# A change to a kernel

A Trainium2 kernel in Tile for eight cores. Each change is traced through the code before it is run; then its result is given, and at the end why.

## The inputs

From the reference program:

~~~python
kernel_name = 'mk_prb_d1_jaxref_r8_a4035f'
~~~

The reference program's inputs, by name, type and shape, before any split over the cores:

~~~text
L0_attn_hidden_states: bfloat16 [16, 256, 128]
L0_attn_Wq: bfloat16 [128, 128]
L0_attn_bq: bfloat16 [128]
L0_attn_Wk: bfloat16 [128, 128]
L0_attn_bk: bfloat16 [128]
L0_attn_Wv: bfloat16 [128, 128]
L0_attn_bv: bfloat16 [128]
L0_ffn_norm1_w: bfloat16 [128]
L0_ffn_norm2_w: bfloat16 [128]
L0_ffn_Wq: bfloat16 [128, 128]
L0_ffn_Wdkv: bfloat16 [64, 128]
L0_ffn_Wuk: bfloat16 [128, 64]
L0_ffn_Wuv: bfloat16 [128, 64]
L0_ffn_Wo: bfloat16 [128, 128]
L0_ffn_ln_g: bfloat16 [64]
L0_ffn_ln_b: bfloat16 [64]
L0_ffn_gate_w: bfloat16 [4, 128]
L0_ffn_gate_b: bfloat16 [4]
L0_ffn_W1: bfloat16 [4, 512, 128]
L0_ffn_b1: bfloat16 [4, 512]
L0_ffn_W2: bfloat16 [4, 128, 512]
L0_ffn_b2: bfloat16 [4, 128]
~~~

## The kernel

This version passes the check below.

~~~python
import ml_dtypes
import numpy as np
from concourse import bass, mybir
from concourse.libnrt import (
    CoreAddress,
    get_dma_mask_from_physical,
    logical_to_physical_core_id,
)
F32 = mybir.dt.float32
BF16 = mybir.dt.bfloat16
ACT = mybir.ActivationFunctionType
ALU = mybir.AluOpType
AX = mybir.AxisListType
ENG = mybir.EngineType
SAFE = 70.0
def input_shard_spec():
    return {"L0_attn_hidden_states": (("core_a", "core_b", "hbm"), None, None)}
def _consts():
    p = np.arange(128)
    ident = np.eye(128)
    rot = np.zeros((128, 128))
    for h in range(16):
        for d in range(4):
            rot[8 * h + d + 4, 8 * h + d] = -1.0
            rot[8 * h + d, 8 * h + d + 4] = 1.0
    jm = np.zeros((128, 4))
    jm[p, (p // 8) % 4] = 1.0
    ho = np.zeros((128, 16))
    ho[p, p // 8] = 1.0
    a = np.concatenate([ident, rot, jm, ho, np.ones((128, 1))], axis=1)
    freq = 1.0 / 10000.0 ** ((p % 4) / 4.0)
    ang = freq[:, None] * np.arange(256)[None, :]
    avg = np.zeros((128, 128))
    avg[p, p // 2] = 0.25
    row0 = np.zeros((128, 128))
    row0[0] = 1.0
    b = np.concatenate([np.cos(ang), np.sin(ang), avg, row0], axis=1)
    key = np.arange(256)[None, None, :]
    qry = 2 * p[:, None, None] + np.arange(2)[None, :, None]
    c = np.where(key <= qry, 0.0, -1e30).reshape(128, 512)
    return [t.astype(ml_dtypes.bfloat16) for t in (a, b, c)]
def kernel(tc, ins, outs):
    nc = tc.nc
    I = {k.replace("L0_", ""): v for k, v in ins.items()}
    out = outs[0]
    x_in = I["attn_hidden_states"]
    ca_np, cb_np, cc_np = _consts()
    ca_d = nc.inline_tensor(ca_np)
    cb_d = nc.inline_tensor(cb_np)
    cc_d = nc.inline_tensor(cc_np)
    v, s, g_, t_ = nc.vector, nc.scalar, nc.gpsimd, nc.tensor
    with (
        tc.sbuf_pool(name="sb", bufs=1) as sb,
        tc.psum_pool(name="psS", bufs=2) as psS,
        tc.psum_pool(name="psO", bufs=1) as psO,
        tc.psum_pool(name="psA", bufs=3) as psA,
    ):
        def T(shape, dt, name):
            return sb.tile(shape, dt, name=name)
        def R(shape, dt, name, bufs=2):
            return sb.tile(shape, dt, name=name, tag=name, bufs=bufs)
        def PA(shape, dt=F32):
            return psA.tile(shape, dt, name="pa", tag="pa")
        def PO(shape=(128, 2, 16, 9)):
            return psO.tile(list(shape), F32, name="po", tag="po")
        def PSS(shape, dt=F32):
            return psS.tile(shape, dt, name="S", tag="S")
        x = T([128, 4, 128], BF16, "x")
        nc.sync.dma_start(
            out=x[:].rearrange("p (b a) d -> p b (a d)", a=2), in_=x_in.rearrange("b (p a) d -> p b (a d)", a=2)
        )
        ca = T([128, ca_np.shape[1]], BF16, "ca")
        s.dma_start(out=ca[:], in_=ca_d[:, :])
        ident, IR = ca[:, 0:128], ca[:, 0:256]
        jmask, hones, one1 = ca[:, 256:260], ca[:, 260:276], ca[:, 276:277]
        cols = T([128, 4], BF16, "cols")
        def column(eng, k, nm, n=128):
            eng.dma_start(out=cols[0:n, k : k + 1], in_=I[nm].rearrange("(p o) -> p o", o=1))
        column(nc.sync, 0, "ffn_norm1_w")
        wdkv = T([64, 128], BF16, "wdkv")
        nc.sync.dma_start(out=wdkv[:], in_=I["ffn_Wdkv"][:, :])
        wq_f = T([128, 128], BF16, "wq_f")
        s.dma_start(out=wq_f[:], in_=I["ffn_Wq"][:, :])
        mhalf = T([128, 4], F32, "mhalf")
        v.memset(mhalf[:], -0.5)
        warm = T([128, 1], F32, "warm")
        s.activation(warm[:], mhalf[:, 0:1], ACT.Exp)
        cb = T([128, cb_np.shape[1]], BF16, "cb")
        nc.sync.dma_start(out=cb[:], in_=cb_d[:, :])
        cs = cb[:, 0:512].rearrange("p (a t) -> p a t", a=2)
        avg, row0 = cb[:, 512:640], cb[:, 640:768]
        column(g_, 2, "ffn_ln_g", 64)
        column(g_, 3, "ffn_ln_b", 64)
        wukv = T([128, 2, 64], BF16, "wukv")
        nc.sync.dma_start(out=wukv[:, 0, :], in_=I["ffn_Wuk"][:, :])
        nc.sync.dma_start(out=wukv[:, 1, :], in_=I["ffn_Wuv"][:, :])
        wqkv = T([128, 384], BF16, "wqkv")
        brow = T([128, 384], BF16, "brow")
        v.memset(brow[:], 0.0)
        for k, c in enumerate("qkv"):
            nc.sync.dma_start(out=wqkv[:, 128 * k : 128 * k + 128], in_=I["attn_W" + c][:, :])
        for k, c in enumerate("qkv"):
            nc.sync.dma_start(out=brow[0:1, 128 * k : 128 * k + 128], in_=I["attn_b" + c].rearrange("(o p) -> o p", o=1))
        gw = T([4, 128], BF16, "gw")
        nc.sync.dma_start(out=gw[:], in_=I["ffn_gate_w"][:, :])
        column(nc.sync, 1, "ffn_norm2_w")
        wo = T([128, 128], BF16, "wo")
        nc.sync.dma_start(out=wo[:], in_=I["ffn_Wo"][:, :])
        w1T = T([128, 4, 512], BF16, "w1T")
        nc.sync.dma_start_transpose(out=w1T[:].rearrange("p e h -> p (e h)").unsqueeze(1), in_=I["ffn_W1"].rearrange("e h d -> (e h) d"))
        w2T = T([128, 4, 512], BF16, "w2T")
        nc.sync.dma_start_transpose(out=w2T[:], in_=I["ffn_W2"].rearrange("e d h -> (e d) h"))
        gb = T([128, 4], BF16, "gb")
        nc.sync.dma_start(out=gb[:], in_=I["ffn_gate_b"].rearrange("(o p) -> o p", o=1).to_broadcast([128, 4]))
        n2b = T([128, 128], BF16, "n2b")
        nc.sync.dma_start(out=n2b[:], in_=I["ffn_norm2_w"].rearrange("(o p) -> o p", o=1).to_broadcast([128, 128]))
        b1 = T([128, 512], BF16, "b1")
        v.memset(b1[:], 0.0)
        nc.sync.dma_start(out=b1[0:4, :], in_=I["ffn_b1"][:, :])
        b2 = T([128, 128], BF16, "b2")
        v.memset(b2[:], 0.0)
        nc.sync.dma_start(out=b2[0:4, :], in_=I["ffn_b2"][:, :])
        cm = T([128, 2, 256], BF16, "cm")
        nc.sync.dma_start(out=cm[:].rearrange("p a c -> p (a c)"), in_=cc_d[:, :])
        tie = T([128, 2, 4], F32, "tie")
        for e in range(4):
            v.memset(tie[:, :, e], 4.0 - e)
        vx = T([128, 4, 16, 9], BF16, "vx")
        g_.memset(vx[:], 1.0)
        oh16 = T([128, 2, 2, 128], BF16, "oh16")
        v.memset(oh16[:], 0.0)
        ones = T([128, 128], BF16, "ones")
        v.memset(ones[:], 1.0)
        P1z = [T([128, 2, 4, 256], BF16, f"P1z{n}") for n in range(4)]
        for n in range(4):
            if n < 2:
                v.memset(P1z[n][:, :, :, 0:128], 0.0)
        bad = T([128, 1], BF16, "bad")
        v.memset(bad[:], 0.0)
        colf = T([128, 4], F32, "colf")
        xn16 = T([128, 4, 128], BF16, "xn16")
        h116 = T([128, 4, 128], BF16, "h116")
        nmr = T([128, 4], F32, "nmr")
        hT = T([128, 512], BF16, "hT")
        xT = T([128, 512], BF16, "xT")
        xrT = T([128, 512], BF16, "xrT")
        mv = T([128, 4, 2], F32, "mv")
        ve = T([128, 2, 4], F32, "ve")
        rr = T([128, 2, 4], F32, "rr")
        rstd, rh = rr[:, 0, :], rr[:, 1, :]
        def ln_stats(b):
            s2 = slice(2 * b, 2 * b + 2)
            sts = []
            for i in (2 * b, 2 * b + 1):
                sts.append(R([128, 6], F32, "st", 4))
                v.bn_stats(sts[-1][:], x[:, i, :])
            for k, i in enumerate((2 * b, 2 * b + 1)):
                v.bn_aggr(mv[:, i, :], sts[k][:])
            v.tensor_scalar(ve[:, 1, s2], mv[:, s2, 1], 1.0 + 1e-6, 1e-11, ALU.mult, ALU.add)
            g_.tensor_tensor(rh[:, s2], ve[:, 1, s2], mhalf[:, 0:2], ALU.pow)
        def ln_rstd():
            v.tensor_scalar(ve[:, 0, :], mv[:, :, 1], 1e-5, None, ALU.add)
            g_.tensor_tensor(rstd, ve[:, 0, :], mhalf[:], ALU.pow)
        def ln_h(b):
            pt = PA([128, 256], BF16)
            for k, i in enumerate((2 * b, 2 * b + 1)):
                v.tensor_scalar(h116[:, i, :], x[:, i, :], mv[:, i, 0:1], rh[:, i : i + 1], ALU.subtract, ALU.mult)
                t_.transpose(pt[:, 128 * k : 128 * k + 128], h116[:, i, :], ident)
            dst = hT[:, 256 * b : 256 * b + 256].rearrange("p (c a) -> p a c", a=2)
            src = pt[:].rearrange("p (a c) -> p a c", a=2)
            s.copy(dst, src)
        wqT = T([128, 256], BF16, "wqT")
        wdT = T([128, 64], BF16, "wdT")
        wkvT = T([64, 384], BF16, "wkvT")
        def mla_weights_q():
            p = PA([128, 64])
            t_.matmul(p[:], wdkv[:], ident[0:64, 0:64], start=True, stop=True)
            s.activation(wdT[:], p[:], ACT.Copy, scale=colf[:, 0:1])
            p = PA([128, 256])
            t_.matmul(p[:], wq_f[:], IR, start=True, stop=True)
            s.activation(wqT[:], p[:], ACT.Copy, scale=colf[:, 0:1])
        def mla_weights_kv():
            p = PA([64, 384])
            t_.matmul(p[:, 0:256], wukv[:, 0, :], IR, start=True, stop=True)
            t_.matmul(p[:, 256:384], wukv[:, 1, :], ident, start=True, stop=True)
            s.copy(wkvT[:], p[:])
        qT = T([128, 4, 512], BF16, "qT")
        qra = T([128, 512], BF16, "qra")
        kT = T([128, 512], BF16, "kT")
        latT = T([64, 512], BF16, "latT")
        lat = T([128, 4, 64], BF16, "lat")
        mvl = T([128, 4, 2], F32, "mvl")
        rl = T([128, 4], F32, "rl")
        jmf = T([128, 4], F32, "jmf")
        pzs, pqs, pts, pvs, pks, pxs = {}, {}, {}, {}, {}, {}
        def mla_z(b):
            s2 = slice(2 * b, 2 * b + 2)
            pz = pzs[b] = PO([128, 2, 64]) if b == 0 else PSS([128, 2, 64])
            for k in range(2):
                i = 2 * b + k
                t_.matmul(pz[:, k, :], hT[:, 128 * i : 128 * i + 128], wdT[:], start=True, stop=True)
        def mla_zstats(b):
            s2 = slice(2 * b, 2 * b + 2)
            pz = pzs[b]
            sts = [R([128, 6], F32, "st", 4) for k in range(2)]
            for k in range(2):
                v.bn_stats(sts[k][:], pz[:, k, :])
            for k in range(2):
                v.bn_aggr(mvl[:, 2 * b + k, :], sts[k][:])
            tm2 = R([128, 2], F32, "tm2")
            v.tensor_scalar(tm2[:], mvl[:, s2, 1], 1e-5, None, ALU.add)
            g_.tensor_tensor(rl[:, s2], tm2[:], mhalf[:, 0:2], ALU.pow)
        def mla_q(b):
            sl = slice(256 * b, 256 * b + 256)
            pq = PSS([128, 2, 256])
            for k in range(2):
                t_.matmul(pq[:, k, :], wqT[:, 128 * k : 128 * k + 128], hT[:, sl], start=True, stop=True)
            pqs[b] = pq
        def mla_qrope(b):
            sl = slice(256 * b, 256 * b + 256)
            qc = R([128, 2, 256], BF16, "qc")
            v.tensor_tensor(qc[:], pqs[b][:], cs, ALU.mult)
            v.tensor_tensor(qra[:, sl], qc[:, 0, :], qc[:, 1, :], ALU.add)
        def mla_qmask(b):
            sl = slice(256 * b, 256 * b + 256)
            for j in range(4):
                v.tensor_scalar(qT[:, j, sl], qra[:, sl], jmask[:, j : j + 1], None, ALU.mult)
        def mla_lat(b):
            sl = slice(256 * b, 256 * b + 256)
            pt = PA([64, 2, 128], BF16)
            for k in range(2):
                i = 2 * b + k
                v.tensor_scalar(lat[:, i, :], pzs[b][:, k, :], mvl[:, i, 0:1], rl[:, i : i + 1], ALU.subtract, ALU.mult)
                t_.transpose(pt[:, k, :], lat[:, i, :], ident)
            pts[b] = pt
        def mla_latT(b):
            sl = slice(256 * b, 256 * b + 256)
            pt = pts[b]
            s.activation(latT[:, sl], pt[:].rearrange("p a c -> p (a c)"), ACT.Identity, bias=colf[0:64, 3:4], scale=colf[0:64, 2:3])
        def mla_kv(b):
            s2 = slice(2 * b, 2 * b + 2)
            sl = slice(256 * b, 256 * b + 256)
            pk = PA([128, 2, 256])
            for k in range(2):
                t_.matmul(pk[:, k, :], wkvT[:, 128 * k : 128 * k + 128], latT[:, sl], start=True, stop=True)
            pv = PA([128, 2, 128])
            for k in range(2):
                i = 2 * b + k
                t_.matmul(pv[:, k, :], latT[:, 128 * i : 128 * i + 128], wkvT[:, 256:384], start=True, stop=True)
            pks[b], pvs[b] = pk, pv
        def mla_krope(b):
            sl = slice(256 * b, 256 * b + 256)
            kc = R([128, 2, 256], BF16, "qc")
            v.tensor_tensor(kc[:], pks[b][:], cs, ALU.mult)
            v.tensor_tensor(kT[:, sl], kc[:, 0, :], kc[:, 1, :], ALU.add)
        def mla_v(b):
            s2 = slice(2 * b, 2 * b + 2)
            pv = pvs[b]
            s.copy(
                vx[:, s2, :, 0:8].rearrange("p a h d -> p (a h) d"),
                pv[:].rearrange("p a (h d) -> p (a h) d", d=8),
            )
        sqk = T([128, 2, 512], BF16, "sqk")
        mqk = T([16, 2], F32, "mqk")
        flag = T([1, 1], mybir.dt.int32, "flag")
        def bound_square(n):
            src = (qra, kT)[n]
            g_.tensor_tensor(sqk[:, n, :], src[:], src[:], ALU.mult)
        def bound_max(n):
            p = PA([16, 512])
            t_.matmul(p[:], hones, sqk[:, n, :], start=True, stop=True)
            v.tensor_reduce(mqk[:, n : n + 1], p[:], AX.X, ALU.max)
        def bound_flag():
            ok = T([16, 1], F32, "ok")
            v.tensor_tensor(ok[:], mqk[:, 0:1], mqk[:, 1:2], ALU.mult)
            v.tensor_scalar(ok[:], ok[:], 8.0 * SAFE ** 2, None, ALU.is_lt)
            v.tensor_scalar(bad[0:16, :], ok[:], -1.0, 1.0, ALU.mult, ALU.add)
            p = PA([1, 1])
            t_.matmul(p[:], bad[:], one1, start=True, stop=True)
            v.tensor_copy(flag[:], p[:])
        attn = T([128, 4, 128], BF16, "attn")
        scale = float(8.0 ** -0.5)
        def normalise(b, po):
            rs = R([128, 2, 16], F32, "rs")
            v.reciprocal(rs[:], po[:, :, :, 8])
            v.tensor_tensor(
                attn[:, 2 * b : 2 * b + 2, :].rearrange("p a (h d) -> p (a h) d", d=8),
                po[:, :, :, 0:8].rearrange("p a h d -> p (a h) d"),
                rs[:].rearrange("p a h -> p (a h)").unsqueeze(2).to_broadcast([128, 32, 8]),
                ALU.mult,
            )
        def att_scores(b, n):
            c0 = 256 * b
            gp, r = n % 2, n // 2
            S = PSS([128, 2, 512])
            for gi in range(2):
                g = 2 * gp + gi
                rows = slice(32 * g, 32 * g + 32)
                if r == 0:
                    lhs, rhs = kT[rows, c0 + 128 : c0 + 256], qT[rows, :, c0 + 128 : c0 + 256]
                else:
                    lhs, rhs = kT[rows, c0 : c0 + 128], qT[rows, 2 * r - 2 : 2 * r, c0 : c0 + 256]
                t_.matmul(S[:, gi, :], lhs, rhs, start=True, stop=True, tile_position=(32 * g, 0))
            return S
        masks = []
        def att_exp(b, n, S):
            gp, r = n % 2, n // 2
            if r == 0:
                P = P1z[2 * b + gp][:].rearrange("p g j q -> p (g j) q")[:, :, 128:256]
                s.activation(P, S[:].rearrange("p g (j q) -> p (g j) q", j=4), ACT.Exp, scale=scale)
                masks.append(g_.affine_select(P, P, pattern=[[0, 8], [1, 128]], compare_op=ALU.is_ge, fill=0.0, base=0, channel_multiplier=-1))
                return None
            P = R([128, 4, 256], BF16, "P0", 4)
            s.activation(P[:].rearrange("p j q -> p (j q)"), S[:].rearrange("p g c -> p (g c)"), ACT.Exp, scale=scale)
            g_.affine_select(
                P[:, :, 0:128], P[:, :, 0:128], pattern=[[0, 4], [1, 128]],
                compare_op=ALU.is_ge, fill=0.0, base=0, channel_multiplier=-1,
            )
            return P
        def att_pv(b, n, P, po):
            gp, r = n % 2, n // 2
            for gi in range(2):
                for jj in range(2):
                    j = 2 * r - 2 + jj
                    h = 4 * (2 * gp + gi) + j
                    for k in range(2):
                        t_.matmul(po[:, k, h, :], P1z[2 * b + gp][:, gi, j, k::2], vx[:, 2 * b + 1, h, :], start=True, stop=False)
                        t_.matmul(po[:, k, h, :], P[:, 2 * gi + jj, k::2], vx[:, 2 * b, h, :], start=False, stop=True)
        def attention_max(b):
            po = PO()
            for k in range(2):
                for g in range(4):
                    rows = slice(32 * g, 32 * g + 32)
                    sc = R([128, 4, 256], F32, "sc", 1)
                    for hh in range(2):
                        S = PSS([128, 2, 256])
                        for jj in range(2):
                            t_.matmul(
                                S[:, jj, :], qT[rows, 2 * hh + jj, 256 * b + k : 256 * b + 256 : 2], kT[rows, 256 * b : 256 * b + 256],
                                start=True, stop=True, tile_position=(32 * g, 0),
                            )
                        v.scalar_tensor_tensor(
                            sc[:, 2 * hh : 2 * hh + 2], S[:], scale, cm[:, k, :].unsqueeze(1).to_broadcast([128, 2, 256]), ALU.mult, ALU.add
                        )
                    mx = R([128, 4], F32, "mx", 1)
                    v.tensor_reduce(mx[:], sc[:], AX.X, ALU.max)
                    v.tensor_tensor(sc[:], sc[:], mx[:].unsqueeze(2).to_broadcast([128, 4, 256]), ALU.subtract)
                    pe = R([128, 4, 256], BF16, "pe", 1)
                    s.activation(pe[:], sc[:], ACT.Exp)
                    pp = PA([128, 4, 2, 128], BF16)
                    for j in range(4):
                        for c in range(2):
                            t_.transpose(pp[:, j, c, :], pe[:, j, 128 * c : 128 * c + 128], ident)
                    peT = R([128, 4, 2, 128], BF16, "peT", 1)
                    v.tensor_copy(peT[:], pp[:])
                    for j in range(4):
                        h = 4 * g + j
                        for c in range(2):
                            t_.matmul(po[:, k, h, :], peT[:, j, c, :], vx[:, 2 * b + c, h, :], start=(c == 0), stop=(c == 1))
            normalise(b, po)
        eq = T([128, 4, 128], BF16, "eq")
        kn = T([128, 4, 128], BF16, "kn")
        kv = T([128, 4, 128], BF16, "kv")
        qeT = T([128, 512], BF16, "qeT")
        nmx = T([128, 4, 2], F32, "nmx")
        sm = T([128, 4, 2], F32, "sm")
        rsm = T([128, 4, 2], F32, "rsm")
        base = T([128, 4, 128], F32, "base")
        pls = {}
        def lm_x(b):
            pt = PA([128, 2, 128], BF16)
            for k in range(2):
                i = 2 * b + k
                s.activation(xn16[:, i, :], x[:, i, :], ACT.Identity, bias=nmr[:, i : i + 1], scale=rstd[:, i : i + 1])
                t_.transpose(pt[:, k, :], xn16[:, i, :], ident)
            pxs[b] = pt
        def lm_xT(b):
            pt = pxs[b]
            s.copy(xT[:, 256 * b : 256 * b + 256], pt[:].rearrange("p a c -> p (a c)"))
        def lm_proj(i):
            pl = pls[i] = PA([128, 384])
            t_.matmul(pl[:], xT[:, 128 * i : 128 * i + 128], wqkv[:], start=True, stop=False)
            t_.matmul(pl[:], row0, brow[:], start=False, stop=True)
        def lm_max(i):
            pl = pls[i]
            v.tensor_reduce(nmx[:, i, :], pl[:, 0:256].rearrange("p (a c) -> p a c", a=2), AX.X, ALU.max, negate=True)
        def lm_exp(i):
            pl = pls[i]
            s.activation(eq[:, i, :], pl[:, 0:128], ACT.Exp, bias=nmx[:, i, 0:1], accum_out=sm[:, i, 0:1])
            s.activation(kn[:, i, :], pl[:, 128:256], ACT.Exp, bias=nmx[:, i, 1:2], accum_out=sm[:, i, 1:2])
        def lm_kn(i):
            pl = pls[i]
            v.reciprocal(rsm[:, i, :], sm[:, i, :])
            v.tensor_scalar(kn[:, i, :], kn[:, i, :], rsm[:, i, 1:2], None, ALU.mult)
            v.tensor_tensor(kv[:, i, :], kn[:, i, :], pl[:, 256:384], ALU.mult)
        def landmark_b(b):
            pt = PA([128, 2, 128], BF16)
            for k in range(2):
                t_.transpose(pt[:, k, :], eq[:, 2 * b + k, :], ident)
            v.tensor_copy(qeT[:, 256 * b : 256 * b + 256], pt[:].rearrange("p a c -> p (a c)"))
            pm = PA([128, 128])
            for k in range(2):
                t_.matmul(pm[:], avg, kn[:, 2 * b + k, :], start=(k == 0), stop=(k == 1))
            klm = R([128, 128], BF16, "klm")
            v.tensor_copy(klm[:], pm[:])
            yield
            pmg = PA([128, 2, 128])
            for k in range(2):
                t_.matmul(pmg[:, 1, :], kn[:, 2 * b + k, :], kv[:, 2 * b + k, :], start=(k == 0), stop=(k == 1))
            t_.matmul(pmg[:, 0, :], klm[:], klm[:], start=True, stop=True)
            mg = R([128, 2, 128], BF16, "mg")
            v.tensor_copy(mg[:], pmg[:])
            yield
            pg = PA([128, 128])
            t_.matmul(pg[:], mg[:, 0, :], mg[:, 1, :], start=True, stop=True)
            MG = R([128, 128], BF16, "MG")
            v.tensor_copy(MG[:], pg[:])
            yield
            pl2 = PA([128, 2, 128])
            for k in range(2):
                i = 2 * b + k
                t_.matmul(pl2[:, k, :], qeT[:, 128 * i : 128 * i + 128], MG[:], start=True, stop=True)
            for k in range(2):
                i = 2 * b + k
                v.scalar_tensor_tensor(base[:, i, :], pl2[:, k, :], rsm[:, i, 0:1], x[:, i, :], ALU.mult, ALU.add)
            yield
        woX = T([128, 136], BF16, "woX")
        gwf = T([128, 4], F32, "gwf")
        gw16 = T([128, 8], BF16, "gw16")
        wgf = T([128, 4], F32, "wgf")
        sgw = T([128, 4], F32, "sgw")
        lgx = T([128, 4, 4], F32, "lgx")
        def hi_lo(dst, src):
            v.tensor_copy(dst[:, 0:4], src)
            v.tensor_tensor(dst[:, 4:8], src, dst[:, 0:4], ALU.subtract)
        def gate_weights():
            v.tensor_copy(colf[:, 1:2], cols[:, 1:2])
            p = PA([128, 4])
            t_.matmul(p[:], gw[:], ident[0:4, 0:4], start=True, stop=True)
            v.tensor_scalar(gwf[:], p[:], colf[:, 1:2], None, ALU.mult)
            hi_lo(gw16, gwf[:])
            p = PA([128, 128], BF16)
            t_.transpose(p[:], wo[:], ident)
            v.tensor_copy(woX[:, 0:128], p[:])
            yield
            p = PA([128, 2, 2, 4])
            t_.matmul(p[:, 0].rearrange("p a c -> p (a c)"), wo[:], gw16[:], start=True, stop=True)
            t_.matmul(p[:, 1].rearrange("p a c -> p (a c)"), ones[:], gw16[:], start=True, stop=True)
            pc = R([128, 2, 2, 4], F32, "pc")
            v.tensor_copy(pc[:], p[:])
            v.tensor_tensor(wgf[:], pc[:, 0, 0, :], pc[:, 0, 1, :], ALU.add)
            v.tensor_tensor(sgw[:], pc[:, 1, 0, :], pc[:, 1, 1, :], ALU.add)
            hi_lo(woX[:, 128:136], wgf[:])
            p = PA([128, 4, 128], BF16)
            for i in range(4):
                t_.transpose(p[:, i, :], x[:, i, :], ident)
            v.tensor_copy(xrT[:], p[:].rearrange("p a c -> p (a c)"))
            yield
            p = PA([128, 4, 2, 4])
            for i in range(4):
                t_.matmul(p[:, i].rearrange("p a c -> p (a c)"), xrT[:, 128 * i : 128 * i + 128], gw16[:], start=True, stop=True)
            lt = R([128, 4, 2, 4], F32, "lt")
            v.tensor_copy(lt[:], p[:])
            v.tensor_tensor(lgx[:], lt[:, :, 0, :], lt[:, :, 1, :], ALU.add)
            v.tensor_tensor(
                lt[:, :, 0, :], mv[:, :, 0].unsqueeze(2).to_broadcast([128, 4, 4]),
                sgw[:].unsqueeze(1).to_broadcast([128, 4, 4]), ALU.mult,
            )
            v.tensor_tensor(lgx[:], lgx[:], lt[:, :, 0, :], ALU.subtract)
            v.tensor_tensor(lgx[:], lgx[:], rstd.unsqueeze(2).to_broadcast([128, 4, 4]), ALU.mult)
            yield
        bs2 = T([128, 4, 128], F32, "bs2")
        osb = T([128, 4, 128], BF16, "osb")
        attnT = T([128, 512], BF16, "attnT")
        def tail(b):
            s2 = slice(2 * b, 2 * b + 2)
            pt = PA([128, 2, 128], BF16)
            for k in range(2):
                t_.transpose(pt[:, k, :], attn[:, 2 * b + k, :], ident)
            v.tensor_copy(attnT[:, 256 * b : 256 * b + 256], pt[:].rearrange("p a c -> p (a c)"))
            pw = PA([128, 2, 136]) if b == 0 else PO((128, 2, 136))
            t_.matmul(pw[:, :, 0:128], ident, xn16[:, s2, :], start=True, stop=False)
            yield
            for k in range(2):
                i = 2 * b + k
                t_.matmul(pw[:, k, 0:128], attnT[:, 128 * i : 128 * i + 128], woX[:, 0:128], start=False, stop=False)
                t_.matmul(pw[:, k, 128:136], attnT[:, 128 * i : 128 * i + 128], woX[:, 128:136], start=False, stop=(k == 1))
            ss = R([128, 2], F32, "ss")
            for k in range(2):
                sq = R([128, 128], F32, "sq", 4)
                s.activation(sq[:], pw[:, k, 0:128], ACT.Square, scale=float(128.0 ** -0.5), accum_out=ss[:, k : k + 1])
            lg = R([128, 2, 4], F32, "lg")
            v.tensor_tensor(lg[:], pw[:, :, 128:132], lgx[:, s2, :], ALU.add)
            v.tensor_tensor(lg[:], pw[:, :, 132:136], lg[:], ALU.add)
            yield
            r2 = R([128, 2], F32, "r2")
            v.tensor_scalar(ss[:], ss[:], 1e-6, None, ALU.add)
            g_.tensor_tensor(r2[:], ss[:], mhalf[:, 0:2], ALU.pow)
            yield
            lm = R([128, 2], F32, "lm")
            for k in range(2):
                v.scalar_tensor_tensor(lg[:, k, :], lg[:, k, :], r2[:, k : k + 1], gb[:], ALU.mult, ALU.add)
            x2r = R([128, 2, 128], BF16, "x2r")
            v.tensor_reduce(lm[:], lg[:], AX.X, ALU.max)
            v.scalar_tensor_tensor(x2r[:, 0, :], pw[:, 0, 0:128], r2[:, 0:1], n2b[:], ALU.mult, ALU.mult)
            for k in range(2):
                v.scalar_tensor_tensor(lg[:, k, :], lg[:, k, :], lm[:, k : k + 1], tie[:, k, :], ALU.is_ge, ALU.mult)
            lt = R([128, 2], F32, "lt2")
            v.tensor_reduce(lt[:], lg[:], AX.X, ALU.max)
            v.scalar_tensor_tensor(x2r[:, 1, :], pw[:, 1, 0:128], r2[:, 1:2], n2b[:], ALU.mult, ALU.mult)
            oh = R([128, 2, 4], F32, "oh")
            v.tensor_tensor(oh[:], lg[:], lt[:].unsqueeze(2).to_broadcast([128, 2, 4]), ALU.is_equal)
            v.tensor_tensor(oh16[:, b, :, 0:4], lg[:], lt[:].unsqueeze(2).to_broadcast([128, 2, 4]), ALU.is_equal)
            yield
            xmT = R([128, 4, 2, 128], BF16, "xmT")
            for k in range(2):
                xm = R([128, 4, 128], BF16, "xm", 4)
                pxm = PA([128, 4, 128], BF16)
                for e in range(4):
                    if k == 0 or b == 0:
                        v.tensor_scalar(xm[:, e, :], x2r[:, k, :], oh[:, k, e : e + 1], None, ALU.mult)
                    else:
                        s.activation(xm[:, e, :], x2r[:, k, :], ACT.Copy, scale=oh[:, k, e : e + 1])
                    t_.transpose(pxm[:, e, :], xm[:, e, :], ident)
                v.tensor_copy(xmT[:, :, k, :], pxm[:])
                yield
            po = PA([128, 2, 128], BF16)
            for k in range(2):
                t_.transpose(po[:, k, :], oh16[:, b, k, :], ident)
            ohT = R([128, 256], BF16, "ohT")
            s.copy(ohT[:], po[:].rearrange("p a c -> p (a c)"))
            for k in range(2):
                t_.matmul(pw[:, k, 0:128], ohT[:, 128 * k : 128 * k + 128], b2[:], start=False, stop=True, skip_group_check=True)
            v.tensor_tensor(bs2[:, s2, :], base[:, s2, :], pw[:, :, 0:128], ALU.add)
            yield
            hsb = R([128, 4, 256], BF16, "hsb")
            for j in range(4):
                H = PSS([128, 256])
                for e in range(4):
                    t_.matmul(H[:], w1T[:, e, 128 * j : 128 * j + 128], xmT[:, e].rearrange("p k c -> p (k c)"), start=(e == 0), stop=False)
                t_.matmul(H[:], b1[:, 128 * j : 128 * j + 128], ohT[:], start=False, stop=True)
                if j % 2 == 0:
                    s.activation(hsb[:, j, :], H[:], ACT.Relu)
                else:
                    v.tensor_scalar(hsb[:, j, :], H[:], 0.0, None, ALU.max)
                yield
            for k in range(2):
                i = 2 * b + k
                py = PSS([128, 4, 128])
                for j in range(4):
                    t_.matmul(py[:], hsb[:, j, 128 * k : 128 * k + 128], w2T[:, j], start=(j == 0), stop=(j == 3))
                for e in range(4):
                    dst = bs2[:, i, :] if e < 3 else osb[:, i, :]
                    v.scalar_tensor_tensor(dst, py[:, e, :], oh[:, k, e : e + 1], bs2[:, i, :], ALU.mult, ALU.add)
                yield
        recv = T([128, 8, 4, 128], BF16, "recv")
        ov = out.rearrange("(r b) (p a) d -> r p b (a d)", b=2, a=2)
        def step(gen, n=1):
            for _ in range(n):
                next(gen, None)
        def run(gen):
            for _ in gen:
                pass
        with tc.manual_schedule(engines={ENG.PE, ENG.Activation, ENG.DVE, ENG.Pool}):
            ln_stats(0)
            ln_stats(1)
            v.tensor_copy(colf[:, 0:1], cols[:, 0:1])
            ln_rstd()
            mla_weights_q()
            ln_h(0)
            ln_h(1)
            mla_z(0)
            mla_q(0)
            mla_z(1)
            mla_zstats(0)
            v.scalar_tensor_tensor(nmr[:], mv[:, :, 0], -1.0, rstd, ALU.mult, ALU.mult)
            mla_weights_kv()
            mla_zstats(1)
            for n in (2, 3):
                g_.memset(P1z[n][:, :, :, 0:128], 0.0)
            v.tensor_copy(colf[0:64, 2:4], cols[0:64, 2:4])
            mla_lat(0)
            lm_x(0)
            mla_latT(0)
            lm_xT(0)
            mla_kv(0)
            mla_qrope(0)
            lm_x(1)
            mla_v(0)
            mla_qmask(0)
            lm_proj(0)
            lm_xT(1)
            mla_krope(0)
            mla_lat(1)
            lm_max(0)
            S = {0: att_scores(0, 0)}
            mla_q(1)
            mla_qrope(1)
            P = {0: att_exp(0, 0, S[0])}
            mla_latT(1)
            S[1] = att_scores(0, 1)
            gw_, lb0, lb1 = gate_weights(), landmark_b(0), landmark_b(1)
            t0, t1 = tail(0), tail(1)
            def fill(n):
                if n == 0:
                    mla_qmask(1)
                    mla_kv(1)
                elif n == 1:
                    lm_exp(0)
                    lm_kn(0)
                    mla_krope(1)
                    bound_square(0)
                elif n == 2:
                    mla_v(1)
                    lm_proj(1)
                    lm_max(1)
                elif n == 3:
                    lm_exp(1)
                    lm_kn(1)
                    lm_proj(2)
                    lm_max(2)
                elif n == 4:
                    lm_exp(2)
                    lm_kn(2)
                    lm_proj(3)
                    lm_max(3)
                elif n == 5:
                    bound_square(1)
                    lm_exp(3)
                    lm_kn(3)
                    step(gw_)
                elif n == 6:
                    step(gw_, 2)
                elif n == 7:
                    step(t0)
                    step(gw_)
                    step(lb0)
                elif n == 8:
                    step(t0)
                    step(lb0, 2)
                elif n == 9:
                    step(t0)
                    step(lb0)
                elif n == 10:
                    step(t0)
                else:
                    step(t0, 2)
            po = {}
            for n in range(12):
                if n:
                    P[n] = att_exp(n // 6, n % 6, S[n])
                if n + 2 < 12:
                    S[n + 2] = att_scores((n + 2) // 6, (n + 2) % 6)
                m = n - 1
                if m % 6 == 2:
                    po[m // 6] = PO()
                if m >= 0 and m % 6 >= 2:
                    att_pv(m // 6, m % 6, P[m], po[m // 6])
                if m % 6 == 5 and m > 0:
                    normalise(m // 6, po[m // 6])
                fill(n)
            att_pv(1, 5, P[11], po[1])
            normalise(1, po[1])
            step(t1)
            step(t0)
            step(lb1, 2)
            step(t1)
            step(t0)
            step(t1)
            step(lb1, 2)
            bound_max(0)
            step(t0)
            step(t1)
            step(t0)
            step(t1, 2)
            step(t0)
            step(t1)
            run(t0)
            bound_max(1)
            bound_flag()
            run(t1)
            unsafe = nc.values_load(
                flag[0:1, 0:1], engines=[ENG.PE, ENG.Activation, ENG.DVE, ENG.Pool], min_val=0, max_val=16
            )
        with tc.If(unsafe != 0, preferred_fallthrough_block=False):
            for b in range(2):
                attention_max(b)
                run(tail(b))
        tc.hold_ready_signals([list(range(8))], behind=masks[1].ins)
        with tc.collective(replica_groups=[list(range(8))], shared_outs=[recv[:]], sems=1) as cc:
            for arm in tc.SwitchCoreId([ENG.Pool, ENG.SP, ENG.Activation], n=128):
                rank = arm.logical % 8
                chip0 = arm.logical - rank
                if rank:
                    dst = logical_to_physical_core_id(chip0, arm.node_id_4)
                    ca_ = CoreAddress.from_physical(dst)
                    cc.remote_dma(
                        recv[:, rank, :, :], osb[:], remote_sem=cc.sems[0],
                        pid=ca_.pnc, routing_id=ca_.rid,
                        dma_engine_mask=get_dma_mask_from_physical(arm.pa.phys, dst),
                    )
                else:
                    cc.wait_entry_barrier(synchronizes=[recv[:]])
                    total = 0
                    for r in range(1, 8):
                        src = logical_to_physical_core_id(chip0 + r, arm.node_id_4)
                        total += bin(get_dma_mask_from_physical(src, arm.pa.phys)).count("1")
                    nc.sync.dma_start(out=ov[0], in_=osb[:].rearrange("p (b a) d -> p b (a d)", a=2))
                    cc.wait_inc(cc.sems[0], total, acquire=[recv[:]])
                    rv = recv[:].rearrange("p r (b a) d -> p r b (a d)", a=2)
                    for eng, lo, hi in ((nc.sync, 1, 4), (nc.scalar, 4, 8)):
                        for b in range(2):
                            eng.dma_start(out=ov[lo:hi, :, b].rearrange("r p f -> p r f"), in_=rv[:, lo:hi, b])
~~~

## The check

Each version is built for the chip and then run in the instruction-level simulator with its race detector on. The run must end, and the outputs must be finite and agree with the reference within bounds. A version can fail by a data race, a semaphore race, a deadlock, NaN or inf, wrong values, a read of memory that it has not written, or a refusal by the build. The simulator fills memory that was never written with NaN and refuses most reads of bytes that still belong to an earlier tile. Tile gives a tile its slot at its first write; tiles of one tag take their slots in the order in which the code first writes them, while other ready work may be reordered; a deadlock over slots is found when the kernel is built. The race detector takes semaphore waits and drains, with what follows from them, as order. Queue order serves between TensorE's matmuls and transposes, except in the row-tile case below; on another engine it does not order a compute instruction's write after an earlier compute instruction's read, whatever the distance. It also counts as data races, when nothing orders them, two engines on one PSUM bank and 32-partition quadrant, reads included; two matmuls from different row tiles of one tiling mode into one bank and quadrant; and two Pool instructions in which different Q7 cores both read or both write the same 16 partitions, the cores being counted from each operand's start partition. A wait on an engine's compute instruction covers its earlier compute instructions. Most reads of SBUF or PSUM bytes last written under another tensor's name are refused, padding included.

## Change 1, to the kernel above

~~~diff
--- before.py
+++ after.py
@@ -192,10 +192,11 @@
         mvl = T([128, 4, 2], F32, "mvl")
         rl = T([128, 4], F32, "rl")
         jmf = T([128, 4], F32, "jmf")
+        po_z = PO([128, 4, 64])
         pzs, pqs, pts, pvs, pks, pxs = {}, {}, {}, {}, {}, {}
         def mla_z(b):
             s2 = slice(2 * b, 2 * b + 2)
-            pz = pzs[b] = PO([128, 2, 64]) if b == 0 else PSS([128, 2, 64])
+            pz = pzs[b] = po_z[:, 2 * b : 2 * b + 2, :]
             for k in range(2):
                 i = 2 * b + k
                 t_.matmul(pz[:, k, :], hT[:, 128 * i : 128 * i + 128], wdT[:], start=True, stop=True)
@@ -544,15 +545,19 @@
                 else:
                     v.tensor_scalar(hsb[:, j, :], H[:], 0.0, None, ALU.max)
                 yield
-            for k in range(2):
-                i = 2 * b + k
-                py = PSS([128, 4, 128])
+            pys = []
+            for k in range(2):
+                i = 2 * b + k
+                py = PA([128, 4, 128])
                 for j in range(4):
                     t_.matmul(py[:], hsb[:, j, 128 * k : 128 * k + 128], w2T[:, j], start=(j == 0), stop=(j == 3))
-                for e in range(4):
-                    dst = bs2[:, i, :] if e < 3 else osb[:, i, :]
-                    v.scalar_tensor_tensor(dst, py[:, e, :], oh[:, k, e : e + 1], bs2[:, i, :], ALU.mult, ALU.add)
+                pys.append(py)
                 yield
+            for k, e in ((0, 0), (0, 1), (1, 0), (0, 2), (1, 1), (0, 3), (1, 2), (1, 3)):
+                i = 2 * b + k
+                dst = bs2[:, i, :] if e < 3 else osb[:, i, :]
+                v.scalar_tensor_tensor(dst, pys[k][:, e, :], oh[:, k, e : e + 1], bs2[:, i, :], ALU.mult, ALU.add)
+            yield
         recv = T([128, 8, 4, 128], BF16, "recv")
         ov = out.rearrange("(r b) (p a) d -> r p b (a d)", b=2, a=2)
         def step(gen, n=1):
@@ -571,10 +576,10 @@
             ln_h(1)
             mla_z(0)
             mla_q(0)
-            mla_z(1)
+            mla_weights_kv()
             mla_zstats(0)
             v.scalar_tensor_tensor(nmr[:], mv[:, :, 0], -1.0, rstd, ALU.mult, ALU.mult)
-            mla_weights_kv()
+            mla_z(1)
             mla_zstats(1)
             for n in (2, 3):
                 g_.memset(P1z[n][:, :, :, 0:128], 0.0)
@@ -590,65 +595,73 @@
             mla_qmask(0)
             lm_proj(0)
             lm_xT(1)
+            mla_q(1)
             mla_krope(0)
+            S = {0: att_scores(0, 0)}
+            mla_qrope(1)
+            S[1] = att_scores(0, 1)
+            lm_max(0)
             mla_lat(1)
-            lm_max(0)
-            S = {0: att_scores(0, 0)}
-            mla_q(1)
-            mla_qrope(1)
             P = {0: att_exp(0, 0, S[0])}
-            mla_latT(1)
-            S[1] = att_scores(0, 1)
             gw_, lb0, lb1 = gate_weights(), landmark_b(0), landmark_b(1)
             t0, t1 = tail(0), tail(1)
-            def fill(n):
+            def before(n):
                 if n == 0:
+                    lm_proj(1)
                     mla_qmask(1)
+                elif n == 1:
+                    mla_latT(1)
+                    lm_exp(0)
+                    lm_max(1)
+                elif n == 2:
                     mla_kv(1)
-                elif n == 1:
-                    lm_exp(0)
+                    lm_exp(1)
+                elif n == 3:
+                    lm_proj(2)
+                elif n == 4:
+                    lm_proj(3)
+            def after(n):
+                if n == 1:
                     lm_kn(0)
-                    mla_krope(1)
                     bound_square(0)
                 elif n == 2:
+                    mla_krope(1)
                     mla_v(1)
-                    lm_proj(1)
-                    lm_max(1)
+                    lm_kn(1)
                 elif n == 3:
-                    lm_exp(1)
-                    lm_kn(1)
-                    lm_proj(2)
                     lm_max(2)
-                elif n == 4:
                     lm_exp(2)
                     lm_kn(2)
-                    lm_proj(3)
+                    step(gw_)
+                elif n == 4:
                     lm_max(3)
-                elif n == 5:
-                    bound_square(1)
                     lm_exp(3)
                     lm_kn(3)
                     step(gw_)
+                elif n == 5:
+                    bound_square(1)
+                    step(gw_)
+                    step(lb0)
                 elif n == 6:
-                    step(gw_, 2)
+                    step(gw_)
+                    step(lb0)
                 elif n == 7:
                     step(t0)
-                    step(gw_)
                     step(lb0)
                 elif n == 8:
                     step(t0)
-                    step(lb0, 2)
+                    step(lb0)
                 elif n == 9:
                     step(t0)
-                    step(lb0)
                 elif n == 10:
                     step(t0)
                 else:
-                    step(t0, 2)
+                    step(t0)
             po = {}
             for n in range(12):
                 if n:
                     P[n] = att_exp(n // 6, n % 6, S[n])
+                before(n)
                 if n + 2 < 12:
                     S[n + 2] = att_scores((n + 2) // 6, (n + 2) % 6)
                 m = n - 1
@@ -658,25 +671,29 @@
                     att_pv(m // 6, m % 6, P[m], po[m // 6])
                 if m % 6 == 5 and m > 0:
                     normalise(m // 6, po[m // 6])
-                fill(n)
+                after(n)
             att_pv(1, 5, P[11], po[1])
             normalise(1, po[1])
+            step(t1)
+            step(t0)
             step(t1)
             step(t0)
             step(lb1, 2)
             step(t1)
             step(t0)
-            step(t1)
             step(lb1, 2)
             bound_max(0)
             step(t0)
             step(t1)
             step(t0)
-            step(t1, 2)
+            step(t1)
             step(t0)
             step(t1)
+            step(t0)
+            step(t1)
+            bound_max(1)
+            step(t1)
             run(t0)
-            bound_max(1)
             bound_flag()
             run(t1)
             unsafe = nc.values_load(
~~~

### Trace

1. The diff in order.
 - `po_z = PO([128, 4, 64])`: one tile of tag "po" (bufs 1) replaces a PO and a PSS tile for `pzs[0]` and `pzs[1]`, which become slices of it.
 - End of `tail`: `py` moves from tag "S" to tag "pa" (bufs 3). Both are filled first, then eight interleaved DVE instructions run. This adds one yield.
 - Prologue: `mla_weights_kv` and `mla_z(1)` swap places around `mla_zstats(0)`.
 - `mla_q(1)`, `att_scores(0, 0)`, `mla_qrope(1)`, `att_scores(0, 1)`, `lm_max(0)` and `mla_lat(1)` are reordered. `mla_latT(1)` goes into the loop.
 - `fill` is split into `before` and `after`. The step counts change, as does the epilogue.

2. PSUM space. An S slot is `[128, 2, 512]` fp32, 4 KiB, two banks; two slots make four. "po" is 2*16*9*4 = 1152 bytes, one bank; `po_z` is 4*64*4 = 1024 bytes, which fits. "pa" has three slots of one bank, and `py` is 4*128*4 = 2048 bytes, exactly one bank. The total is eight banks as before. SBUF gains no tile.

3. `po_z` sharing a bank. Does the `start=True` of `mla_z(1)` destroy slices 0 and 1, which `mla_lat(0)` reads later? The Trainium skill's PSUM page says that `first_mm` clears the bits of the bank and not its data, and nothing accumulates here: every `mla_z` matmul is a complete group. Data 0 and 1 survive, and all four slices are written under the name `po_z` before they are read.

4. The same bank across engines. PE writes slices 2 and 3 after DVE's `bn_stats` of 0 and 1. Two engines on one bank and quadrant collide unless ordered, but both accesses are now in one tensor, and Tile orders any same-bank pair of engines within a tensor. Order: z(0), zstats(0), z(1), zstats(1), lat(0), lat(1). Each wait points backwards in the written order, so no cycle. `hT` columns 256 to 511 come from `ln_h(1)`, which is earlier.

5. Tag "po" sequence: `po_z` (last access `mla_lat(1)`, before the loop); `po[0]` (first written at n=3, last read by `normalise(0)` at n=6); `po[1]` (first written at n=9, last read by `normalise(1)` after the loop); `pw` of `t1` (first `step(t1)`, after it). Each holder ends before its successor's first write. The indexing `pz[:, k, :]` works on a slice as on a tile.

6. Tag "S", two slots. q(0) is held until `mla_qrope(0)`; q(1) takes the second slot. `att_scores(0, 0)` needs the slot of q(0), whose `mla_qrope(0)` stands above. `att_scores(0, 1)` needs the slot of q(1), and `mla_qrope(1)` is written between them. At n=0 `S[2]` needs `S[0]`, read by `att_exp(0, 0)` before the loop. At n=1 `att_exp` reads `S[1]` before `S[3]`; n=9 ends with `S[11]`. Afterwards the `H` tiles each close inside one step. No waiting chain.

7. Tag "pa", three slots, counting live tiles in the prologue. lat(0) and `lm_x(0)`: 2; `mla_latT(0)` and `lm_xT(0)`: 0. `mla_kv(0)`: 2; `lm_x(1)`: 3; `mla_v(0)`: 2; `lm_proj(0)`: 3; `lm_xT(1)`: 2; `mla_krope(0)`: 1 (`pl` 0). `mla_lat(1)`: 2.

8. The same count in the loop. n=0 `lm_proj(1)`: 3 (pl 0, pt 1, pl 1). n=1 `mla_latT(1)`: 2, `lm_kn(0)`: 1. n=2 `mla_kv(1)`: 3; does anything allocate before a release? `att_scores` uses tag "S", and m=1 does no `att_pv`. Then `mla_krope(1)`, `mla_v(1)` and `lm_kn(1)` give 0. n=3 `lm_proj(2)`: 1, released by `lm_kn(2)`, before `step(gw_)`. n=4 is alike. n=5 and 6 use tiles closed within a step. From n=7 `pw` of `t0` holds one, with at most one or two temporary ones beside it. The maximum is exactly three.

9. Epilogue. Sections of `tail`: 1 attnT, 2 logits, 3 r2, 4 one-hot, 5 and 6 xm, 7 bs2, 8 to 11 `H`, 12 and 13 `py`, 14 the sums. The loop takes `t0` through 1 to 5 (n=7 to 11). After it: t1:1, t0:6, t1:2, t0:7 (`pw` released), lb1 1 and 2, t1:3, t0:8, lb1 3 and 4, `bound_max(0)`, t0:9, t1:4, t0:10, t1:5, t0:11, t1:6, t0:12 (one `py` live), t1:7 (temporary `po`, 2), `bound_max(1)` (2), t1:8, then `run(t0)` 13 (2) and 14 (0). `bound_flag` takes one. `run(t1)` ends 9 to 14 with two. No excess.

10. Producers before consumers. Is `base` ready for section 7? lb0 runs four stages at n=5 to 8, and t0:7 is after the loop; lb1 stage 4 precedes t1:7. `gw_` runs its three stages at n=3, 4, 5; `woX` and `lgx` are first read at n=8. `rsm` for tiles 0 and 1 comes from `lm_kn` at n=1 and 2, tiles 2 and 3 at n=3 and 4. `kT` of batch 1 is written at n=2; `att_scores(1, 0)` runs at n=4. `qT` of batch 1 comes at n=0. `vx` of batch 1 comes at n=2, used from n=9. `bound_square(0)` at n=1 follows both `qra` halves; `bound_square(1)` at n=5 follows both `kT` halves.
 `lm_max(i)` precedes `lm_exp(i)` for i=0 to 3, and `lm_exp(i)` precedes `lm_kn(i)`.

11. The interleaved sums. Sequence (0,0),(0,1),(1,0),(0,2),(1,1),(0,3),(1,2),(1,3): for each k, e runs 0,1,2,3, so e=3 writes `osb` from a `bs2` holding e=0 to 2. The operands are one PSUM tensor, one SBUF pointer scalar and one SBUF tensor, the legal single PSUM input. All start at partition 0. In-place reads after writes on DVE are tracked by Tile.

12. Row tiles. `att_scores` writes `S[:, gi, :]`, 512 fp32 each, so the two row tiles keep separate banks. The rotation of slots in step 6 always passes through a reader on another engine. `masks` still gets n=0 and n=1 first, so `masks[1]` is the same Pool instruction. In the `If`, `attention_max` finishes its PO by `normalise` before `tail(1)` takes one; `py` fits three "pa" slots there too, since `pw` ends at section 7.

13. Weighing. The riskiest new access is the write of `mla_z(1)` into a bank whose first half is still to be read. It is closed by per-tensor bank ordering and by `start=True` clearing bits only. The tightest count, three "pa" tiles at n=0 and n=2, closes through `mla_latT(1)` and `lm_kn(0)` standing before `mla_kv(1)`. No fault was found; the forecast is a pass.

Verdict before the run: it passes the check (chance of passing: 90 in 100).

### Result

The version produced NaN or inf.

~~~text
concourse.bass_interp.WorkerFailure: Worker process crashed during simulation: 1 (exit code 1), 2 (exit code 1), 3 (exit code 1), 4 (exit code 1), 5 (exit code 1), 6 (exit code 1), 7 (exit code 1), 8 (exit code 1)
Worker 1 raised bass_rust.NonfiniteError: pa_363 has 32768 nan elements, 100%
(The other workers' errors are in this exception's `raised`, and on stderr.)
~~~

## Trying a fix

Worker 1 names a tile of tag "pa" in which all 32768 elements are NaN. That is one `pk[:, k, :]` matmul of `mla_kv`, 128 by 256, or a `[128, 2, 128]` tile; the message prints neither the instruction nor the line. In `mla_kv`, the operand `latT` comes through `lat` from the pair of `pzs`. The recounted order writes every operand before its use, so the only new storage on that path is `po_z`: `mla_z(1)` writes with `start=True` into the bank whose first half `mla_lat(0)` reads later. That this shared bank is the source is likely, not shown. A repair has to give batch 1 its own bank. Tag "S" has a free slot there, while the reordered prologue can stay.

~~~diff
--- before.py
+++ after.py
@@ -193,9 +193,8 @@
         rl = T([128, 4], F32, "rl")
         jmf = T([128, 4], F32, "jmf")
-        po_z = PO([128, 4, 64])
         pzs, pqs, pts, pvs, pks, pxs = {}, {}, {}, {}, {}, {}
         def mla_z(b):
             s2 = slice(2 * b, 2 * b + 2)
-            pz = pzs[b] = po_z[:, 2 * b : 2 * b + 2, :]
+            pz = pzs[b] = PO([128, 2, 64]) if b == 0 else PSS([128, 2, 64])
             for k in range(2):
                 i = 2 * b + k
~~~

Batch 0 and batch 1 no longer share a bank, so no write falls between the statistics and the read of `mla_lat(0)`. Tag "S" now carries q(0), z(1), q(1) and then `S[0]`, which waits for `mla_qrope(1)`; that DVE work needs nothing from `S[0]`, so no cycle is seen. PSUM still totals eight banks. The main risk is that the message belongs to another tile and the NaN stays. Chance of passing: 22 in 100.

The patched version produced NaN or inf.

~~~text
concourse.bass_interp.WorkerFailure: Worker process crashed during simulation: 1 (exit code 1), 2 (exit code 1), 3 (exit code 1), 4 (exit code 1), 5 (exit code 1), 6 (exit code 1), 7 (exit code 1), 8 (exit code 1)
Worker 1 raised bass_rust.NonfiniteError: pa_364 has 32768 nan elements, 100%
(The other workers' errors are in this exception's `raised`, and on stderr.)
~~~

### A second try, on top of the first

The run shows that the cause of the first try was wrong: with `po_z` split the same NaN stays, and the tile's number moves only from 363 to 364, as the tile added requires. The fault is the control flow of `after(n)`. The old `fill(n)` tested `n == 0` first; `after(n)` starts at `n == 1` and ends in a bare `else: step(t0)`, meant for n=11. At n=0 that `else` also runs, so section 1 of `tail(0)` is emitted before any `normalise(0)`. Its transposes read `attn`, never written, into `pt`, `[128, 2, 128]`: 128*2*128 = 32768 elements, all NaN. `t0` also gets one step too many. A repair has to bind that branch to n=11. `before` has no `else`. The shared `po_z` is restored.

~~~diff
--- before.py
+++ after.py
@@ -193,8 +193,9 @@
         rl = T([128, 4], F32, "rl")
         jmf = T([128, 4], F32, "jmf")
+        po_z = PO([128, 4, 64])
         pzs, pqs, pts, pvs, pks, pxs = {}, {}, {}, {}, {}, {}
         def mla_z(b):
             s2 = slice(2 * b, 2 * b + 2)
-            pz = pzs[b] = PO([128, 2, 64]) if b == 0 else PSS([128, 2, 64])
+            pz = pzs[b] = po_z[:, 2 * b : 2 * b + 2, :]
             for k in range(2):
                 i = 2 * b + k
@@ -655,5 +656,5 @@
                 elif n == 10:
                     step(t0)
-                else:
+                elif n == 11:
                     step(t0)
             po = {}
~~~

Section 1 of `t0` now runs first at n=7, after `normalise(0)` at n=6, and the loop takes exactly five sections, so `woX`, `lgx` and `base` precede their readers. Live tiles of tag "pa" peak at three at n=0 and n=2, with each release written before the next allocation. The remaining risk is a fault hidden behind the NaN, in the restored `po_z` or in the two held `py` tiles; none is seen in the recount. Chance of passing: 91 in 100.

The patched version passed the check.

The run confirms that the early `step(t0)` at n=0 was the fault. Binding the branch to n=11 cures it, adds no order and gives up no part of the change, since the shared `po_z` is back; the patched version was not run on a chip. The first try chose its tile by a guess, since the message names neither instruction nor line: the tile that it took for "one `pk[:, k, :]` matmul of `mla_kv`" was in fact `pt` of `tail(0)`. Its sentence "The recounted order writes every operand before its use" is false too: `attn` is not written before section 1 of `tail(0)` reads it.

## Why change 1 failed

The deciding rule is Python's: a bare `else` takes every value that no earlier branch names, and `after(n)` is called for each n from 0 to 11. Before the change, the `if n == 0:` branch of `fill` caught 0. The check's NaN fill made the early read visible.

On a chip (not run) harm follows from the code: `attnT` for batch 0 is written only in that section, so it would keep the transpose of whatever bytes lay in `attn`, and feed the `pw` matmuls for batch 0.

The trace in hindsight. Step 9 is where it went wrong: "The loop takes `t0` through 1 to 5 (n=7 to 11)". It assumed that `else:` meant n=11 and never evaluated `after(0)`. Six steps are taken in the failing version: section 1 at n=0, then 2 to 6 at n=7 to 11. Sections 2 to 13 of `t0` therefore each come one step earlier than step 9 lists them, and its slot counts after the loop are off too. In the patched version its list of sections holds.

Step 8 fails with it. At n=0, `pl` 0, `pt` and `pl` 1 already fill the three "pa" slots, and the early section asks for another `pt` and `pw`. "From n=7 `pw` of `t0` holds one" is false of the failing version; `pw` was requested at n=0. "The maximum is exactly three" therefore does not hold for tiles requested in written order, and step 13 repeats that count. The NaN report shows that the run reached the simulator despite this.

Step 10 listed producers such as `base` and `woX` but omitted `attn` before section 1, the pair that failed. Its claim that `woX` and `lgx` are first read at n=8 is false of the failing version as well: section 2 of `t0` reads them at n=7, which is still after the third stage of `gw_` at n=5.

Steps 3 and 4, on the bank shared through `po_z`, hold: splitting that tile left the NaN in place, and the patched version passes with it shared.

To carry over. When a dispatch on a loop index is split into two functions, evaluate each chain for every index, the first included, and see which values fall into a bare `else`. A generator advanced there must still find its inputs written.
